# MLP phase: the ragged last pair of intermediate columns computes its gate and up remainders in one shared matmul product

A Trainium2 kernel in raw Bass, reviewed for correctness before it was run.

## The reference

~~~python
import numpy as np
import jax
import jax.numpy as jnp
def _softmax(x, axis=-1):
    return jax.nn.softmax(x, axis=axis)
def _gelu(x):
    return jax.nn.gelu(x, approximate=True)
def _silu(x):
    return jax.nn.silu(x)
def _sigmoid(x):
    return jax.nn.sigmoid(x)
def _layernorm(x, axis=-1, eps=1e-05):
    m = jnp.mean(x, axis=axis, keepdims=True)
    v = jnp.var(x, axis=axis, keepdims=True)
    return (x - m) / jnp.sqrt(v + eps)
def _scatter_add(tgt, idx, src, axis=0):
    return tgt.at[idx].add(src)
def _segment_sum(src, seg, n):
    return jax.ops.segment_sum(src, seg, n)
kernel_name = 'mk_seq_postln_d1_jaxref_r4_d7de12'
def setup_inputs(seed: int=0):
    np.random.seed(seed)
    _w = jnp.asarray
    def _L0_attn_setup():
        import jax, jax.numpy as jnp
        import numpy as np
        H = 1024
        D = H // 4
        key = jax.random.key(seed)
        k1, k2, k3, k4, k5 = jax.random.split(key, 5)
        x = jax.random.normal(k1, (4, 1024, H), dtype=jnp.float32)
        s_in = 1.0 / np.sqrt(H)
        Wqkv = jax.random.normal(k2, (H, 3 * D), dtype=jnp.float32) * s_in
        bqkv = jax.random.normal(k3, (3 * D,), dtype=jnp.float32) * 0.01
        Wo = jax.random.normal(k4, (D, H), dtype=jnp.float32) * (1.0 / np.sqrt(D))
        bo = jax.random.normal(k5, (H,), dtype=jnp.float32) * 0.01
        return {'x': x, 'Wqkv': Wqkv, 'bqkv': bqkv, 'Wo': Wo, 'bo': bo}
    _L0_attn_in = _L0_attn_setup()
    def _L0_ffn_setup():
        import jax, jax.numpy as jnp
        import numpy as np
        HID = 1024
        INTER = 2752
        BITS = 4
        PACK = 8
        MAXQ = 15
        GROUP = 128
        def _dequant(qweight, scales, qzeros, g_idx):
            shifts = jnp.arange(PACK, dtype=jnp.uint32) * BITS
            qw = qweight.astype(jnp.uint32)
            w = (qw[:, None, :] >> shifts[None, :, None] & MAXQ).reshape(-1, qweight.shape[1])
            qz = qzeros.astype(jnp.uint32)
            z = ((qz[:, :, None] >> shifts[None, None, :] & MAXQ) + 1).reshape(qzeros.shape[0], -1)
            s = scales[g_idx]
            return (w.astype(scales.dtype) - z[g_idx].astype(scales.dtype)) * s
        key = jax.random.key(seed)
        ks = jax.random.split(key, 16)
        def qw(k, K, N):
            return jax.random.randint(k, (K // PACK, N), 0, 2147483647, dtype=jnp.int32)
        def qz(k, G, N):
            return jax.random.randint(k, (G, N // PACK), 0, 2147483647, dtype=jnp.int32)
        def sc(k, G, N):
            return jax.random.uniform(k, (G, N), jnp.float32, 0.001, 0.01)
        Gk = HID // GROUP
        Gd = INTER // GROUP
        return {'x': jax.random.normal(ks[0], (4, 512, HID), jnp.float32), 'gate_qweight': qw(ks[1], HID, INTER), 'gate_scales': sc(ks[2], Gk, INTER), 'gate_qzeros': qz(ks[3], Gk, INTER), 'gate_g_idx': (jnp.arange(HID) // GROUP).astype(jnp.int32), 'up_qweight': qw(ks[4], HID, INTER), 'up_scales': sc(ks[5], Gk, INTER), 'up_qzeros': qz(ks[6], Gk, INTER), 'up_g_idx': (jnp.arange(HID) // GROUP).astype(jnp.int32), 'down_qweight': qw(ks[7], INTER, HID), 'down_scales': sc(ks[8], Gd, HID), 'down_qzeros': qz(ks[9], Gd, HID), 'down_g_idx': (jnp.arange(INTER) // GROUP).astype(jnp.int32)}
    _L0_ffn_in = _L0_ffn_setup()
    _d = {'L0_attn_x': _L0_attn_in['x'], 'L0_attn_Wqkv': _L0_attn_in['Wqkv'], 'L0_attn_bqkv': _L0_attn_in['bqkv'], 'L0_attn_Wo': _L0_attn_in['Wo'], 'L0_attn_bo': _L0_attn_in['bo'], 'L0_ffn_gate_qweight': _L0_ffn_in['gate_qweight'], 'L0_ffn_gate_scales': _L0_ffn_in['gate_scales'], 'L0_ffn_gate_qzeros': _L0_ffn_in['gate_qzeros'], 'L0_ffn_gate_g_idx': _L0_ffn_in['gate_g_idx'], 'L0_ffn_up_qweight': _L0_ffn_in['up_qweight'], 'L0_ffn_up_scales': _L0_ffn_in['up_scales'], 'L0_ffn_up_qzeros': _L0_ffn_in['up_qzeros'], 'L0_ffn_up_g_idx': _L0_ffn_in['up_g_idx'], 'L0_ffn_down_qweight': _L0_ffn_in['down_qweight'], 'L0_ffn_down_scales': _L0_ffn_in['down_scales'], 'L0_ffn_down_qzeros': _L0_ffn_in['down_qzeros'], 'L0_ffn_down_g_idx': _L0_ffn_in['down_g_idx']}
    _x0 = _d['L0_attn_x']
    _d['L0_attn_x'] = jax.random.normal(jax.random.fold_in(jax.random.key(seed), 1), (1, 2048, 1024), dtype=_x0.dtype)
    del _x0
    return _d
def reference(L0_attn_x, L0_attn_Wqkv, L0_attn_bqkv, L0_attn_Wo, L0_attn_bo, L0_ffn_gate_qweight, L0_ffn_gate_scales, L0_ffn_gate_qzeros, L0_ffn_gate_g_idx, L0_ffn_up_qweight, L0_ffn_up_scales, L0_ffn_up_qzeros, L0_ffn_up_g_idx, L0_ffn_down_qweight, L0_ffn_down_scales, L0_ffn_down_qzeros, L0_ffn_down_g_idx):
    def _L0_attn_ref(x, Wqkv, bqkv, Wo, bo):
        import jax, jax.numpy as jnp
        import numpy as np
        H = 1024
        D = H // 4
        B, S, C = x.shape
        d = C // 4
        qkv = jnp.einsum('bsc,cf->bsf', x, Wqkv) + bqkv
        qkv = qkv.reshape(B, S, 3, d)
        q, k, v = (qkv[:, :, 0], qkv[:, :, 1], qkv[:, :, 2])
        scale = 1.0 / jnp.sqrt(jnp.float32(d)).astype(x.dtype)
        attn = jnp.einsum('bqd,bkd->bqk', q, k) * scale
        attn = jax.nn.softmax(attn, axis=-1)
        out = jnp.einsum('bqk,bkd->bqd', attn, v)
        return jnp.einsum('bqd,dc->bqc', out, Wo) + bo
    def _L0_ffn_ref(x, gate_qweight, gate_scales, gate_qzeros, gate_g_idx, up_qweight, up_scales, up_qzeros, up_g_idx, down_qweight, down_scales, down_qzeros, down_g_idx):
        import jax, jax.numpy as jnp
        import numpy as np
        HID = 1024
        INTER = 2752
        BITS = 4
        PACK = 8
        MAXQ = 15
        GROUP = 128
        def _dequant(qweight, scales, qzeros, g_idx):
            shifts = jnp.arange(PACK, dtype=jnp.uint32) * BITS
            qw = qweight.astype(jnp.uint32)
            w = (qw[:, None, :] >> shifts[None, :, None] & MAXQ).reshape(-1, qweight.shape[1])
            qz = qzeros.astype(jnp.uint32)
            z = ((qz[:, :, None] >> shifts[None, None, :] & MAXQ) + 1).reshape(qzeros.shape[0], -1)
            s = scales[g_idx]
            return (w.astype(scales.dtype) - z[g_idx].astype(scales.dtype)) * s
        Wg = _dequant(gate_qweight, gate_scales, gate_qzeros, gate_g_idx)
        Wu = _dequant(up_qweight, up_scales, up_qzeros, up_g_idx)
        Wd = _dequant(down_qweight, down_scales, down_qzeros, down_g_idx)
        xf = x.reshape(-1, x.shape[-1])
        h = jax.nn.silu(xf @ Wg) * (xf @ Wu)
        out = h @ Wd
        return out.reshape(x.shape[:-1] + (Wd.shape[1],))
    x = L0_attn_x
    x = _layernorm(x + _L0_attn_ref(x, L0_attn_Wqkv, L0_attn_bqkv, L0_attn_Wo, L0_attn_bo), axis=-1)
    x = _layernorm(x + _L0_ffn_ref(x, L0_ffn_gate_qweight, L0_ffn_gate_scales, L0_ffn_gate_qzeros, L0_ffn_gate_g_idx, L0_ffn_up_qweight, L0_ffn_up_scales, L0_ffn_up_qzeros, L0_ffn_up_g_idx, L0_ffn_down_qweight, L0_ffn_down_scales, L0_ffn_down_qzeros, L0_ffn_down_g_idx), axis=-1)
    return x
_drawn_inputs = setup_inputs
def setup_inputs(seed=0):
    import zlib
    import numpy as np
    out = dict(_drawn_inputs(seed))
    spreads = {}
    factors = {'L0_attn_bqkv': 4.418, 'L0_attn_bo': 4.74}
    for name, (base, spread) in spreads.items():
        noise = np.random.default_rng([zlib.crc32(name.encode()), seed]).standard_normal(out[name].shape)
        drawn = base * np.exp(spread * noise) if base else spread * noise
        out[name] = jnp.asarray(drawn.astype(out[name].dtype))
    for name, factor in factors.items():
        out[name] = (out[name] * factor).astype(out[name].dtype)
    return out
~~~

## The kernel before

This version passed the check below.

Parts that the change does not touch are left out, as marked.

~~~python
import numpy as np
import concourse.bass as bass
from concourse import mybir
from concourse.alu_op_type import AluOpType as ALU
ACT = mybir.ActivationFunctionType
F32 = mybir.dt.float32
F32R = mybir.dt.float32r
BF16 = mybir.dt.bfloat16
I32 = mybir.dt.int32
AX_X = mybir.AxisListType.X
P = 128
BANK = 512
TOKENS, HID, HEAD, INTER = 2048, 1024, 256, 2752
PACK, BITS = 8, 4
EPS = 1e-5
CHUNK = 512
CHUNKS = TOKENS // CHUNK
TT = CHUNK // P
KT = HID // P
HT = HEAD // P
NKEY = TOKENS // P
KB = TOKENS // BANK
NH = HID // BANK
HALF = TOKENS // 2
HALVES = TOKENS // HALF
HC = HALF // BANK
HTT = HALF // P
PAIR = 2 * P
PAIRS = -(-INTER // PAIR)
INTER_PAD = PAIRS * PAIR
GROUPS_IN = HID // 128
GROUPS_DOWN = INTER // 128
BLOCKS = PAIRS + 1
ROW_IN = PAIR + PAIR // 2
ROW_DOWN = HID + HID // 2
QUAD = 4
UNIT = QUAD * PAIR
assert UNIT == HID and QUAD * ROW_IN == ROW_DOWN
SBUF_FIRST = 16512
class Map:
    def __init__(self, nc, at):
        self.nc, self.at = nc, at
    def put(self, name, shape, dtype):
        t = self.nc.alloc_sbuf_tensor_at(name, shape, dtype, offset=self.at)
        self.at += -(-int(np.prod(shape[1:])) * (2 if dtype == BF16 else 4) // 32) * 32
        assert self.at <= self.nc.sbuf_usable_end, (name, self.at)
        return t
class Steps:
    def __init__(self, eng, sem, value):
        self.eng, self.sem, self.value = eng, sem, value
    def mark(self, ins):
# ... lines 52 to 55 left out
def wait_apart(eng, keep, sem, value):
    value = value if isinstance(value, int) else eng.to_reg(value)
    eng.wait_ge(keep["const"], 3)
    eng.wait_ge(sem, value)
def three_pass(pe, out, lhs, rhs, first, last):
    pe.matmul(out, lhs[0], rhs[0], start=first, stop=False)
    pe.matmul(out, lhs[0], rhs[1], start=False, stop=False)
    return pe.matmul(out, lhs[1], rhs[0], start=False, stop=last)
def phase_qkv(nc, d, ps, keep, sem):
    m = Map(nc, keep["end"])
# ... lines 66 to 68 left out
    x_f32 = m.put("a_x_f32", [P, KT, CHUNK], F32)
    x_hi = m.put("a_x_hi", [P, KT, CHUNK], F32R)
    x_lo = m.put("a_x_lo", [P, KT, CHUNK], F32R)
    q_hl = m.put("a_q_hl", [P, 2, HT, CHUNK], F32R)
    v_f32 = m.put("a_v_f32", [P, TT, HEAD], F32)
# ... lines 74 to 84 left out
    zbf["up"] = m.put("a_zbf_up", [P, INTER_PAD], BF16)
    assert m.at <= keep["end"] + 4 * KT * 3 * HEAD
    tab_in, tab_out, z_done = sem("a_tab_in"), sem("a_tab_out"), sem("a_z_done")
    k_hi, k_lo, v_hi, v_lo = keep["k_hi"], keep["k_lo"], keep["v_hi"], keep["v_lo"]
# ... lines 89 to 91 left out
    q_out = sem("a_q_out")
    whi_done, wlo_done = sem("a_whi_done"), sem("a_wlo_done")
    xhi_done, xlo_done = sem("a_xhi_done"), sem("a_xlo_done")
    x_used = sem("a_x_used")
    qk_ready, v_ready = sem("a_qk_ready"), sem("a_v_ready")
# ... lines 97 to 127 left out
    with nc.Block() as block:
        @block.sync
        def _(sp):
# ... lines 131 to 135 left out
            def chunk(c, fetch):
                if fetch:
                    for k in range(KT):
                        sp.wait_ge(xlo_done, KT * c + k + 1)
                        sp.dma_start(x_f32[:, k, :], x_src[k][:, bass.ts(c + 1, CHUNK)]).then_inc(x_in[k], 16)
                sp.wait_ge(qklo_done, 4 * c + 4 + 2)
# ... lines 142 to 152 left out
        def _(pool):
# ... lines 154 to 156 left out
            for name in ("gate", "up"):
                tab = d["table_" + name].rearrange("(g b) w -> g b w", b=BLOCKS)
                src = d["scales_" + name].rearrange("g (b n) -> g b n", n=PAIR)
                pool.dma_start(tab[:, 0:PAIRS, 0:PAIR], src).then_inc(tab_out, 16)
                pool.dma_start(tab[:, PAIRS:BLOCKS, 0:PAIR], src[:, 0:1, :]).then_inc(tab_out, 16)
            pool.dma_start(d["table_down"][:, 0:HID], d["scales_down"]).then_inc(tab_out, 16)
            pool.memset(keep["ident"][:, :], 0.0).then_inc(keep["const"], 1)
# ... lines 164 to 167 left out
            for n, name in enumerate(("gate", "up")):
                pool.wait_ge(z_done, n + 1)
                tab = d["table_" + name].rearrange("(g b) w -> g b w", b=BLOCKS)
                src = zbf[name][0:GROUPS_IN, :].bitcast(F32).rearrange("g (b n) -> g b n", n=PAIR // 2)
                pool.dma_start(tab[:, 0:PAIRS, PAIR:ROW_IN], src).then_inc(tab_out, 16)
                pool.dma_start(tab[:, PAIRS:BLOCKS, PAIR:ROW_IN], src[:, 0:1, :]).then_inc(tab_out, 16)
            pool.wait_ge(z_done, 3)
            pool.dma_start(d["table_down"][:, HID:ROW_DOWN], zbf["down"][0:GROUPS_DOWN, 0:HID].bitcast(F32)
# ... lines 176 to 178 left out
        def _(act):
            for k in range(KT):
                act.wait_ge(w_in[k], 16)
                act.activation(w_hi[:, k, :], w_f32[:, k, :], ACT.Copy).then_inc(whi_done, 1)
                act.wait_ge(x_in[k], 16)
                act.activation(x_hi[:, k, :], x_f32[:, k, :], ACT.Copy).then_inc(xhi_done, 1)
            act.wait_ge(bias_in, 32)
            def chunk(c, fetch):
# ... lines 187 to 194 left out
                if fetch:
                    for k in range(KT):
# ... lines 197 to 199 left out
                        else:
                            act.wait_ge(v_ready, TT * c + TT)
                        act.activation(x_hi[:, k, :], x_f32[:, k, :], ACT.Copy).then_inc(xhi_done, 1)
                for t in range(TT):
                    act.wait_ge(v_done, TT * c + TT + t + 1)
                    act.activation(v_hi[:, bass.ds(c * TT + t, 1), :].rearrange("p a h -> p (a h)"),
                                   v_f32[:, t, :], ACT.Copy).then_inc(vhi_done, 1)
            act.sem_inc(q_out, 16)
            with act.Fori(0, CHUNKS - 1) as c:
# ... lines 209 to 211 left out
        def _(dve):
            dve.sem_inc(qklo_done, 4)
            dve.sem_inc(v_done, TT)
            for k in range(KT):
                dve.wait_ge(whi_done, k + 1)
                dve.tensor_tensor(w_lo[:, k, :], w_f32[:, k, :], w_hi[:, k, :].bitcast(F32), ALU.subtract
                                  ).then_inc(wlo_done, 1)
                dve.wait_ge(xhi_done, k + 1)
                dve.tensor_tensor(x_lo[:, k, :], x_f32[:, k, :], x_hi[:, k, :].bitcast(F32), ALU.subtract
                                  ).then_inc(xlo_done, 1)
            dve.wait_ge(tab_in, 16 * 6)
            dve.wait_ge(wlo_done, KT)
            step = Steps(dve, sem("a_step"), 0)
            unpack_zeros(dve, step)
            form_rows(dve, step)
            dve.wait_ge(bias_in, 32)
            def chunk(c, fetch):
                for f in range(4):
# ... lines 230 to 234 left out
                    dve.scalar_tensor_tensor(out=lo, in0=ps[:, f, :], scalar=bias_col[:, f:f + 1], in1=hi.bitcast(F32),
                                             op0=ALU.add, op1=ALU.subtract).then_inc(qklo_done, 1)
                if fetch:
                    for k in range(KT):
                        dve.wait_ge(xhi_done, KT * (c + 1) + k + 1)
                        dve.tensor_tensor(x_lo[:, k, :], x_f32[:, k, :], x_hi[:, k, :].bitcast(F32), ALU.subtract
                                          ).then_inc(xlo_done, 1)
                for t in range(TT):
                    dve.wait_ge(v_ready, TT * c + t + 1)
# ... lines 244 to 256 left out
        def _(pe):
            with pe.Fori(0, CHUNKS) as c:
                for k in range(KT):
                    pe.wait_ge(wlo_done, k + 1)
                    pe.wait_ge(xlo_done, KT * c + k + 1)
                    for f in range(4):
                        if k == 0:
# ... lines 264 to 267 left out
                        if k == KT - 1:
                            mm.then_inc(qk_ready, 1)
                for k in range(KT):
                    for t in range(TT):
# ... lines 272 to 276 left out
                        if k == KT - 1 and t < TT - 1:
                            mm.then_inc(v_ready, 1)
                    mm.then_inc(x_used if k < KT - 1 else v_ready, 1)
def layer_norm_steps(dve, keep, x, stats, mv, step, var_done):
    for h in range(NH):
# ... lines 282 to 285 left out
def phase_attention(nc, d, ps, keep, sem, feed):
# ... lines 287 to 291 left out
    RING = 4
# ... lines 293 to 317 left out
    with nc.Block() as block:
# ... lines 319 to 342 left out
        def _(pool):
            rows = Steps(pool, feed.row_step, 0)
            feed.first_rows(pool, rows)
            rows.wait()
            for u in (GA, GB):
                feed.gather(pool, u)
# ... lines 349 to 360 left out
        def _(act):
            act.wait_ge(wo_in, 32)
            for h in range(HT):
                act.activation(wo_hi[:, h, :], wo_f32[:, h, :], ACT.Copy).then_inc(wohi_done, 1)
            def chunk(c, fetch):
                for t in range(TT):
# ... lines 367 to 375 left out
                for k in range(NKEY):
                    act.wait_ge(pt_ready, NKEY * c + k + 1)
                    if k >= RING:
                        act.wait_ge(pv_done, (NKEY - 1) * c + k - RING + 1)
                    act.activation(pt_hi[:, k % RING, :], ps[:, k % 2, :], ACT.Copy).then_inc(pthi_done, 1)
                for h in range(HT):
                    act.wait_ge(o_ready, c + 1)
                    act.activation(o_hi[:, h, :], ps[:, 2 + h, :], ACT.Copy).then_inc(ohi_done, 1)
            with act.Fori(0, CHUNKS - 1) as c:
                chunk(c, True)
            chunk(CHUNKS - 1, False)
        @block.vector
        def _(dve):
# ... lines 389 to 393 left out
            def low(c, k):
                dve.wait_ge(pthi_done, NKEY * c + k + 1)
                dve.tensor_tensor(pt_lo[:, k % RING, :], ps[:, k % 2, :], pt_hi[:, k % RING, :].bitcast(F32),
                                  ALU.subtract).then_inc(ptlo_done, 1)
            def add(j, t):
                dve.wait_ge(proj_ready, TT * j + t + 1)
# ... lines 400 to 446 left out
            FIRST, STEPS = TT + 1, 2 * TT + 1
# ... lines 448 to 460 left out
        def _(pe):
            def project(j, t):
                for n in range(NH):
                    for h in range(HT):
                        lhs = [o[:, h, t * P:(t + 1) * P] for o in (o_hi, o_lo)]
                        rhs = [w[:, h, n * BANK:(n + 1) * BANK] for w in (wo_hi, wo_lo)]
                        mm = three_pass(pe, ps[:, NH * t + n, :], lhs, rhs, h == 0, h == HT - 1)
                mm.then_inc(proj_ready, 1)
            def chunk(c):
                first = isinstance(c, int)
# ... lines 471 to 474 left out
                for t in range(TT):
# ... lines 476 to 479 left out
                    for b in range(KB):
                        for h in range(HT):
                            lhs = [q_hl[:, s, h, t * P:(t + 1) * P] for s in range(2)]
                            rhs = [k[:, h, b * BANK:(b + 1) * BANK] for k in (k_hi, k_lo)]
                            mm = three_pass(pe, ps[:, KB * (t % 2) + b, :], lhs, rhs, h == 0, h == HT - 1)
                    mm.then_inc(scores_ready, 1)
                if not first:
                    for t in range(TT):
# ... lines 488 to 502 left out
                for k in range(NKEY):
                    pe.wait_ge(ptlo_done, NKEY * c + k + 1)
                    for h in range(HT):
                        lhs = [v[:, k, h * P:(h + 1) * P] for v in (v_hi, v_lo)]
                        rhs = [pt[:, k % RING, :] for pt in (pt_hi, pt_lo)]
                        mm = three_pass(pe, ps[:, 2 + h, :], lhs, rhs, k == 0, k == NKEY - 1)
                    mm.then_inc(pv_done if k < NKEY - 1 else o_ready, 1)
                    if k + 2 < NKEY:
                        turn(k + 2)
# ... lines 512 to 522 left out
UNITS = 6
GATES = {GA: (0, 0), GB: (0, 1), UA: (1, 0), UB: (1, 1)}
SZ_SLOT = (1, 2, 0, 1, 2, 0)
SZ_FIRST, SZ_PAIR = (128, 64, 64), (128, 80, 80)
SZ_WITH = (16, 16, 64, 80, 80, 128)
PRO = 4
def unit(g, u):
    return g * UNITS + (PRO + u)
class Feed:
    def __init__(self, nc, d, keep, sem):
# ... lines 533 to 543 left out
        self.silu = m.put("f_silu", [P, 2 * HC, BANK], F32)
        self.x_ring = self.silu[:, :, :].rearrange("p (s n) t -> p s (n t)", s=2)
        self.cur_in = m.put("f_cur_in", [P, 2, KT], I32)
        self.cur_dn = m.put("f_cur_dn", [P, 2], I32)
# ... lines 548 to 554 left out
        self.row_step, self.unit_step = sem("f_row_step"), sem("f_unit_step")
        self.w_made, self.wlo_done = sem("f_w_made"), sem("f_wlo_done")
        self.qdn_src = d["q_down"].rearrange("(t r) n -> t r n", r=P // PACK)
        self.x1_tiles = d["x1_scratch"].rearrange("(h n p) c -> h n p c", h=HALVES, p=P)
# ... lines 559 to 569 left out
    def gather(self, pool, u):
        slot = SZ_SLOT[u]
        if u in GATES:
            w, quad = GATES[u]
            table, width = self.d[("table_gate", "table_up")[w]], ROW_IN
            rows = [self.cur_in[:, w, k:k + 1] for k in range(QUAD * quad, QUAD * quad + QUAD)]
        else:
            table, width, rows = self.d["table_down"], ROW_DOWN, [self.cur_dn[:, u:u + 1]]
        for i, row in enumerate(rows):
            pool.indirect_dma_start(out=self.sz[slot][:, i * width:(i + 1) * width], out_offset=None, in_=table,
                                    in_offset=bass.IndirectOffsetOnAxis(ap=row, axis=0)).then_inc(self.sz_in[slot], 16)
    def unpack(self, dve, g, u):
        n, slot, s = unit(g, u), u % 2, SZ_SLOT[u]
        step = Steps(dve, self.unit_step, n * 2)
        val, sz = self.wt[:, slot, :], self.sz[s]
        if not (isinstance(n, int) and n < 2):
            dve.wait_ge(self.wlo_done, n - 1)
        if u in GATES:
            w, quad = GATES[u]
            dve.wait_ge(self.qin_in[w], (g + 1) * 16 + 16)
            for i in range(QUAD):
                ins = dve.tensor_scalar(val.bitcast(I32)[:, i * PAIR:(i + 1) * PAIR], self.q_in[:, w, :],
                                        BITS * (QUAD * quad + i), 15, ALU.logical_shift_right, ALU.bitwise_and)
            ints = val.bitcast(I32).rearrange("p (i n) -> p i n", i=QUAD)
            val = val.rearrange("p (i n) -> p i n", i=QUAD)
            scale = sz.rearrange("p (i w) -> p i w", i=QUAD)[:, :, 0:PAIR]
            zero = sz.bitcast(BF16).rearrange("p (i w) -> p i w", i=QUAD)[:, :, 2 * PAIR:3 * PAIR]
        else:
            dve.wait_ge(self.qdn_in[u], g * 16 + 16)
            ins = dve.tensor_scalar(val.bitcast(I32), self.q_dn[:, u, :], self.shift[:, 0:1], 15,
# ... lines 600 to 603 left out
        dve.wait_ge(self.sz_in[s], g * SZ_PAIR[s] + (SZ_FIRST[s] + SZ_WITH[u]))
        step.mark(dve.tensor_tensor(val, ints, zero, ALU.subtract))
        step.wait()
        dve.tensor_tensor(val, val, scale, ALU.mult).then_inc(self.w_made, 1)
def phase_mlp(nc, d, ps, keep, sem, feed):
    m = Map(nc, keep["end_const"])
    x_hi, x_lo = m.put("c_x_hi", [P, KT, HALF], F32R), m.put("c_x_lo", [P, KT, HALF], F32R)
    acc = m.put("c_acc", [P, HTT, HID], F32)
    in_hi, in_lo = m.put("c_in_hi", [P, 2, KT, PAIR], F32R), m.put("c_in_lo", [P, 2, KT, PAIR], F32R)
    dn_hi, dn_lo = m.put("c_dn_hi", [P, 2, HID], F32R), m.put("c_dn_lo", [P, 2, HID], F32R)
    h_hi, h_lo = m.put("c_h_hi", [P, 2, HALF], F32R), m.put("c_h_lo", [P, 2, HALF], F32R)
    stats = m.put("c_stats", [P, HTT, NH, 6], F32)
    mv, var_eps, rstd = m.put("c_mv", [P, HTT, 2], F32), m.put("c_var_eps", [P, HTT], F32), m.put("c_rstd", [P, HTT], F32)
    neg_mean = m.put("c_neg_mean", [P, HTT], F32)
    assert m.at <= feed.start
    silu, x_ring, wt = feed.silu, feed.x_ring, feed.wt
    spare = [t.rearrange("p (s k) n -> p s (k n)", s=2).bitcast(F32) for t in (in_hi[:, 1, :, :], in_lo[:, 1, :, :])]
    x0_tiles = [t[:, s, :] for t in (x_ring, *spare, dn_hi[:, :, :].bitcast(F32)) for s in range(2)]
    x0_in = [sem(f"c_x0_in{t}") for t in range(HTT)]
    ring_in, sz_in, row_step, unit_step, w_made, wlo_done = (
        feed.ring_in, feed.sz_in, feed.row_step, feed.unit_step, feed.w_made, feed.wlo_done)
    acc_in = [sem(f"c_acc_in{t}") for t in range(HTT)]
    out_done = [sem(f"c_out_done{t}") for t in range(HTT)]
    ln_step, eps_step, whi_done = sem("c_ln_step"), sem("c_eps_step"), sem("c_whi_done")
    xt_ready, xhi_done, xlo_done = sem("c_xt_ready"), sem("c_xhi_done"), sem("c_xlo_done")
    gate_ready, up_ready = sem("c_gate_ready"), sem("c_up_ready")
    down_ready = sem("c_down_ready")
    silu_done, h_made, hhi_done, hlo_done = sem("c_silu_done"), sem("c_h_made"), sem("c_hhi_done"), sem("c_hlo_done")
    acc_done = sem("c_acc_done")
    var_done, rstd_done, x2_done = sem("c_var_done"), sem("c_rstd_done"), sem("c_x2_done")
    BLK = 2 * HC
    DN = HTT * NH
    XT = HTT * 2
    assert BLK == 4 and DN == 16
    x1_tiles = d["x1_scratch"].rearrange("(h n p) c -> h n p c", h=HALVES, p=P)
    out_tiles = d["out"].rearrange("(h n p) c -> h n p c", h=HALVES, p=P)
    def halves(eng, body):
        for h in range(HALVES):
            with eng.Fori(0, PAIRS - 1) as p:
                body(h, p, p + h * PAIRS, False)
            body(h, PAIRS - 1, h * PAIRS + PAIRS - 1, True)
            yield h
    def more(h, last):
        return not (last and h == HALVES - 1)
    with nc.Block() as block:
        @block.sync
        def _(sp):
            def body(h, p, g, last):
                if more(h, last):
                    for t in range(2):
                        sp.wait_ge(unit_step, unit(g, DN0 + t) * 2 + 1)
                        feed.load_dn(sp, t, p + 1)
                    sp.wait_ge(unit_step, unit(g, GB) * 2 + 1)
                    feed.load_in(sp, 0, p + 2)
                    if last:
                        sp.wait_ge(hlo_done, g * BLK + 2 * BLK)
                        for t in range(HTT):
                            if t >= 2:
                                sp.wait_ge(xt_ready, XT * (h + 1) + 2 * (t - 2) + 2)
                            feed.load_ring(sp, h + 1, t)
                    sp.wait_ge(unit_step, unit(g, UB) * 2 + 1)
                    feed.load_in(sp, 1, p + 2)
            for t in range(2, HTT):
                sp.dma_start(x0_tiles[t], x1_tiles[0, t]).then_inc(x0_in[t], 16)
# ... lines 668 to 684 left out
        def _(pool):
            def body(h, p, g, last):
                def fetch(u):
                    wait_apart(pool, keep, w_made, unit(g, u) - 2)
                    feed.gather(pool, u)
                step = Steps(pool, row_step, g * 2 + (h + 1))
# ... lines 691 to 693 left out
                step.wait()
                fetch(DN0)
                fetch(DN1)
                wait_apart(pool, keep, sz_in[0], g * SZ_PAIR[0] + SZ_FIRST[0])
                step.mark(pool.tensor_scalar(feed.cur_in[:, :, :], feed.cur_in[:, :, :], 1.0, None, ALU.add))
                step.wait()
                if more(h, last):
                    for u in (GA, GB, UA, UB):
                        fetch(u)
# ... lines 703 to 705 left out
            for h in halves(pool, body):
# ... lines 707 to 711 left out
                for t in range(HTT):
                    pool.wait_ge(var_done, HTT * h + t + 1)
                    step.mark(pool.tensor_scalar(var_eps[:, t:t + 1], mv[:, t, 1:2], EPS, None, ALU.add))
                    step.mark(pool.tensor_scalar(neg_mean[:, t:t + 1], mv[:, t, 0:1], -1.0, None, ALU.mult))
                    step.wait()
                    step.mark(pool.tensor_tensor(out=rstd[:, t:t + 1], in0=var_eps[:, t:t + 1],
                                                 in1=keep["minus_half"][:, 0:1], op=ALU.pow))
                    step.wait()
                    pool.tensor_tensor(out=neg_mean[:, t:t + 1], in0=neg_mean[:, t:t + 1], in1=rstd[:, t:t + 1],
                                       op=ALU.mult).then_inc(rstd_done, 1)
        @block.scalar
        def _(act):
            def in_hi_unit(n, w, half):
                out = in_hi[:, w, QUAD * half:QUAD * (half + 1), :].rearrange("p i n -> p (i n)")
                act.wait_ge(w_made, n + 1)
                act.activation(out, wt[:, half, :], ACT.Copy).then_inc(whi_done, 1)
            def x_hi_quad(h, k, bank):
                act.wait_ge(xt_ready, XT * h + k + 1)
                t, quad = k // 2, k % 2
                act.activation(x_hi[:, QUAD * quad:QUAD * (quad + 1), t * P:(t + 1) * P],
                               ps[:, bank, :].rearrange("p (i t) -> p i t", t=P), ACT.Copy).then_inc(xhi_done, 1)
            def body(h, p, g, last):
                for b in range(BLK):
                    act.wait_ge(gate_ready, g * BLK + b + 1)
                    act.wait_ge(hlo_done, g * BLK + b + 1)
                    act.activation(silu[:, b, :], ps[:, b, :], ACT.Silu).then_inc(silu_done, 1)
                    if b < 2:
                        act.wait_ge(w_made, unit(g, DN0 + b) + 1)
                        act.wait_ge(down_ready, g * DN + DN)
                        act.activation(dn_hi[:, b, :], wt[:, b, :], ACT.Copy).then_inc(whi_done, 1)
                def h_high(b):
                    act.wait_ge(h_made, g * BLK + BLK + b + 1)
                    act.activation(h_hi[:, b // HC, (b % HC) * BANK:(b % HC + 1) * BANK], silu[:, b, :], ACT.Copy
                                   ).then_inc(hhi_done, 1)
                if more(h, last):
                    act.wait_ge(gate_ready, g * BLK + BLK)
                    in_hi_unit(unit(g, GA), 0, 0)
                h_high(0)
                if more(h, last):
                    in_hi_unit(unit(g, GB), 0, 1)
                for b in range(1, BLK):
                    h_high(b)
                turned = last and h < HALVES - 1
                if last:
                    for t in range(HTT + 1):
                        if turned and t < HTT:
                            for k in (2 * t, 2 * t + 1):
                                x_hi_quad(h + 1, k, x_bank(k))
                        if t:
                            act.wait_ge(rstd_done, HTT * h + t)
                            act.activation(acc[:, t - 1, :], acc[:, t - 1, :], ACT.Identity, scale=rstd[:, t - 1:t],
                                           bias=neg_mean[:, t - 1:t]).then_inc(x2_done, 1)
                if more(h, last):
                    act.wait_ge(up_ready, g * BLK + BLK)
                    in_hi_unit(unit(g, UA), 1, 0)
                    in_hi_unit(unit(g, UB), 1, 1)
            act.sem_inc(h_made, BLK)
            act.sem_inc(hlo_done, BLK)
            in_hi_unit(0, 0, 0)
            in_hi_unit(1, 0, 1)
            for k in range(XT):
                x_hi_quad(0, k, x0_bank(k))
            in_hi_unit(2, 1, 0)
# ... lines 775 to 778 left out
                pass
        @block.vector
        def _(dve):
            def w_low(n, slot, hi, lo):
                dve.wait_ge(whi_done, n + 1)
                dve.tensor_tensor(lo, wt[:, slot, :], hi.bitcast(F32), ALU.subtract).then_inc(wlo_done, 1)
            def in_low(n, w, half):
                hi, lo = (t[:, w, QUAD * half:QUAD * (half + 1), :].rearrange("p i n -> p (i n)") for t in (in_hi, in_lo))
                w_low(n, half, hi, lo)
            def x_low_quad(h, k, bank):
                dve.wait_ge(xhi_done, XT * h + k + 1)
                t, quad = k // 2, k % 2
                hi, lo = (x[:, QUAD * quad:QUAD * (quad + 1), t * P:(t + 1) * P] for x in (x_hi, x_lo))
                dve.tensor_tensor(lo, ps[:, bank, :].rearrange("p (i t) -> p i t", t=P), hi.bitcast(F32), ALU.subtract
                                  ).then_inc(xlo_done, 1)
            def body(h, p, g, last):
                turned = last and h < HALVES - 1
                step = Steps(dve, ln_step, HTT * h)
                def h_make(b):
                    dve.wait_ge(up_ready, g * BLK + b + 1)
                    dve.wait_ge(silu_done, g * BLK + b + 1)
                    dve.tensor_tensor(silu[:, b, :], silu[:, b, :], ps[:, 4 + b, :], ALU.mult).then_inc(h_made, 1)
                def h_low(b):
                    dve.wait_ge(hhi_done, g * BLK + b + 1)
                    hi, lo = (t[:, b // HC, (b % HC) * BANK:(b % HC + 1) * BANK] for t in (h_hi, h_lo))
                    dve.tensor_tensor(lo, silu[:, b, :], hi.bitcast(F32), ALU.subtract).then_inc(hlo_done, 1)
                def add(n):
                    t, b = n // NH, n % NH
                    part = acc[:, t, b * BANK:(b + 1) * BANK]
                    dve.wait_ge(down_ready, g * DN + DN + n + 1)
                    if b == 0:
                        dve.wait_ge(acc_in[t], 16 * (h + 1))
                    bank = (4 * t + b) % 8 if turned else n % 8
                    dve.tensor_tensor(part, ps[:, bank, :], part, ALU.add).then_inc(acc_done, 1)
                def add_tile(t):
                    for n in range(NH * t, NH * t + NH):
                        add(n)
                    if turned:
                        for k in (2 * t, 2 * t + 1):
                            x_low_quad(h + 1, k, x_bank(k))
                    if last:
                        dve.wait_ge(acc_done, g * DN + DN + NH * (t + 1))
                        layer_norm_steps(dve, keep, acc[:, t, :], stats[:, t, :, :], mv[:, t, :], step, var_done)
                feed.unpack(dve, g, DN0)
                feed.unpack(dve, g, DN1)
                w_low(unit(g, DN0), 0, dn_hi[:, 0, :], dn_lo[:, 0, :])
                w_low(unit(g, DN1), 1, dn_hi[:, 1, :], dn_lo[:, 1, :])
                if more(h, last):
                    feed.unpack(dve, g, GA)
                h_make(0)
                if more(h, last):
                    in_low(unit(g, GA), 0, 0)
                    feed.unpack(dve, g, GB)
                h_make(1)
                h_low(0)
                if more(h, last):
                    in_low(unit(g, GB), 0, 1)
                h_low(1)
                h_make(2)
                h_low(2)
                h_make(3)
                h_low(3)
                if more(h, last):
                    if turned:
                        for t in range(HTT):
                            add_tile(t)
                    feed.unpack(dve, g, UA)
                    if not turned:
                        add_tile(0)
                        add_tile(1)
                    in_low(unit(g, UA), 1, 0)
                    feed.unpack(dve, g, UB)
                    if not turned:
                        add_tile(2)
                        add_tile(3)
                    in_low(unit(g, UB), 1, 1)
                    for t in range(4, 0 if turned else HTT):
                        add_tile(t)
                else:
                    for t in range(HTT):
                        add_tile(t)
            dve.sem_inc(acc_done, DN)
            in_low(0, 0, 0)
            in_low(1, 0, 1)
            for k in range(XT):
                x_low_quad(0, k, x0_bank(k))
            feed.unpack(dve, -1, UA)
            in_low(2, 1, 0)
            feed.unpack(dve, -1, UB)
            in_low(3, 1, 1)
            for h in halves(dve, body):
                pass
        @block.tensor
        def _(pe):
            def turn(h, k, bank):
                t, quad = k // 2, k % 2
                src = x0_tiles[t] if h == 0 else x_ring[:, t % 2, :]
                if quad == 0:
                    if h == 0 and t >= 2:
                        pe.wait_ge(x0_in[t], 16)
                    else:
                        pe.wait_ge(ring_in[t % 2], 16 * (1 if h == 0 else HTT // 2 * (h - 1) + t // 2 + 2))
                cols = src.rearrange("p (r i) -> p i r", i=PACK)
                for i in range(QUAD):
                    tr = pe.transpose(ps[:, bank, i * P:(i + 1) * P], cols[:, QUAD * quad + i, :], keep["ident"][:, :])
                tr.then_inc(xt_ready, 1)
            def body(h, p, g, last):
                turned = last and h < HALVES - 1
                for w, ready in ((0, gate_ready), (1, up_ready)):
                    for j in range(2):
                        for c in range(HC):
                            b = HC * j + c
                            pe.wait_ge(acc_done, g * DN + 8 + 4 * w + b + 1)
                            for i in range(KT):
                                if i == 0 and b < HC and w == 0:
                                    pe.wait_ge(xlo_done, XT * h + 2 * TT * (c + 1))
                                if b == 0 and i % QUAD == 0:
                                    pe.wait_ge(wlo_done, g * UNITS + 2 * w + i // QUAD + 1)
                                cols, toks = slice(j * P, (j + 1) * P), slice(c * BANK, (c + 1) * BANK)
                                mm = three_pass(pe, ps[:, 4 * w + b, :], (in_hi[:, w, i, cols], in_lo[:, w, i, cols]),
                                                (x_hi[:, i, toks], x_lo[:, i, toks]), i == 0, i == KT - 1)
                            mm.then_inc(ready, 1)
                pe.wait_ge(wlo_done, unit(g, DN1) + 1)
                for t in range(HTT):
                    if t % TT == 0:
                        pe.wait_ge(hlo_done, g * BLK + BLK + HC + t // TT + 1)
                    for b in range(NH):
                        n, e = NH * t + b, 4 * t + b if turned else NH * t + b
                        bank = e % 8
                        if e < 4:
                            pe.wait_ge(silu_done, g * BLK + bank + 1)
                        elif e < 8:
                            pe.wait_ge(h_made, g * BLK + BLK + bank - 4 + 1)
                        else:
                            pe.wait_ge(acc_done, g * DN + DN + (n - 4 if turned else n - 8) + 1)
                        for j in range(2):
                            toks, cols = slice(t * P, (t + 1) * P), slice(b * BANK, (b + 1) * BANK)
                            mm = three_pass(pe, ps[:, bank, :], (h_hi[:, j, toks], h_lo[:, j, toks]),
                                            (dn_hi[:, j, cols], dn_lo[:, j, cols]), j == 0, j == 1)
                        mm.then_inc(down_ready, 1)
                    if turned:
                        for k in (2 * t, 2 * t + 1):
                            if t == 0:
                                pe.wait_ge(silu_done, g * BLK + x_bank(k) + 1)
                            elif t == 1:
                                pe.wait_ge(h_made, g * BLK + BLK + x_bank(k) - 4 + 1)
                            else:
                                pe.wait_ge(xlo_done, XT * (h + 1) + k - 4 + 1)
                            turn(h + 1, k, x_bank(k))
            pe.sem_inc(down_ready, DN)
            for k in range(XT):
                if k >= 8:
                    pe.wait_ge(xlo_done, k - 4 + 1)
                turn(0, k, x0_bank(k))
            for h in halves(pe, body):
                if h < HALVES - 1:
                    pe.wait_ge(acc_done, DN * PAIRS * (h + 1) + 14)
                    pe.wait_ge(xlo_done, XT * (h + 1) + 14)
def x0_bank(k):
    return k if k < 8 else 4 + k % 4
def x_bank(k):
    return (4 * (k // 2) + 2 + k % 2) % 8
def build(nc, d, out):
    d["out"] = out
    sems = {}
    def sem(name):
        sems[name] = nc.alloc_semaphore(name)
        return sems[name]
    d["q_scratch"] = nc.dram_tensor("q_scratch", (CHUNKS, P, 2 * HT * CHUNK), F32).ap()
    d["x1_scratch"] = nc.dram_tensor("x1_scratch", (TOKENS, HID), F32).ap()
    d["table_gate"] = nc.dram_tensor("table_gate", (GROUPS_IN * BLOCKS, ROW_IN), F32).ap()
    d["table_up"] = nc.dram_tensor("table_up", (GROUPS_IN * BLOCKS, ROW_IN), F32).ap()
    d["table_down"] = nc.dram_tensor("table_down", (GROUPS_DOWN, ROW_DOWN), F32).ap()
# ... lines 952 to 964 left out
    with nc.psum_tensor("ps", [P, 8, BANK], F32) as ps:
# ... lines 966 to 969 left out
def _blocks(a, wrap):
    out = np.zeros((P, PAIRS, PAIR), a.dtype)
    out.reshape(P, INTER_PAD)[:, :INTER] = a
    out = out.transpose(1, 0, 2)
    return np.ascontiguousarray(np.concatenate([out, out[:wrap]]))
def _wide(a, n, axis):
    shape = list(a.shape)
    shape[axis] = n
    out = np.zeros(shape, a.dtype)
    out[tuple(slice(0, s) for s in a.shape)] = a
    return out
def kernel(**inputs):
    import concourse.bacc as bacc
    from concourse.bass_utils import run_bass_kernel_spmd
    a = {k.removeprefix("L0_"): np.asarray(v) for k, v in inputs.items()}
    x = a["attn_x"].reshape(TOKENS, HID)
    q_down = _wide(a["ffn_down_qweight"], (PAIRS + 1) * PAIR // PACK, 0)
    q_down[PAIRS * PAIR // PACK:] = q_down[:PAIR // PACK]
    arrays = {
        "x": x,
# ... lines 990 to 1007 left out
        "shift": np.tile(np.arange(0, 32, BITS, dtype=np.int32), P // PACK).reshape(P, 1),
# ... lines 1009 to 1011 left out
    d = {k: nc.dram_tensor(k, v.shape, mybir.dt.from_np(v.dtype), kind="ExternalInput").ap() for k, v in arrays.items()}
    out = nc.dram_tensor("out", (TOKENS, HID), F32, kind="ExternalOutput").ap()
# ... lines 1014 to 1017 left out
~~~

## The change

INTER is 2752, so the second half of the last column pair holds only 64 real columns for gate and for up. The change copies gate's 64 remaining weight columns (high and low parts) into the padding columns of the up tile. One product per token bank then yields up on partitions 0-63 and gate on partitions 64-127, in place of two half-empty products. SiLU, the multiply, the high/low split and the down projection work on 64 rows for that half; the shared product saves tensor-engine time in each half of the tokens.

~~~diff
--- before.py
+++ after.py
@@ -26,8 +26,10 @@
 HC = HALF // BANK
 HTT = HALF // P
 PAIR = 2 * P
 PAIRS = -(-INTER // PAIR)
+REST = INTER % P
+assert 0 < REST <= P // 2 and (INTER - REST) // P % 2
 INTER_PAD = PAIRS * PAIR
 GROUPS_IN = HID // 128
 GROUPS_DOWN = INTER // 128
 BLOCKS = PAIRS + 1
@@ -626,8 +628,9 @@
     out_done = [sem(f"c_out_done{t}") for t in range(HTT)]
     ln_step, eps_step, whi_done = sem("c_ln_step"), sem("c_eps_step"), sem("c_whi_done")
     xt_ready, xhi_done, xlo_done = sem("c_xt_ready"), sem("c_xhi_done"), sem("c_xlo_done")
     gate_ready, up_ready = sem("c_gate_ready"), sem("c_up_ready")
+    rest_moved = sem("c_rest_moved")
     down_ready = sem("c_down_ready")
     silu_done, h_made, hhi_done, hlo_done = sem("c_silu_done"), sem("c_h_made"), sem("c_hhi_done"), sem("c_hlo_done")
     acc_done = sem("c_acc_done")
     var_done, rstd_done, x2_done = sem("c_var_done"), sem("c_rstd_done"), sem("c_x2_done")
@@ -642,8 +645,10 @@
             with eng.Fori(0, PAIRS - 1) as p:
                 body(h, p, p + h * PAIRS, False)
             body(h, PAIRS - 1, h * PAIRS + PAIRS - 1, True)
             yield h
+    def shared(last, b):
+        return last and b >= HC
     def more(h, last):
         return not (last and h == HALVES - 1)
     with nc.Block() as block:
         @block.sync
@@ -730,19 +735,28 @@
                 t, quad = k // 2, k % 2
                 act.activation(x_hi[:, QUAD * quad:QUAD * (quad + 1), t * P:(t + 1) * P],
                                ps[:, bank, :].rearrange("p (i t) -> p i t", t=P), ACT.Copy).then_inc(xhi_done, 1)
             def body(h, p, g, last):
+                if last:
+                    act.wait_ge(whi_done, unit(g, DN0))
+                    act.activation(in_hi[:, 1, :, P + P // 2:PAIR], in_hi[:, 0, :, P:P + P // 2].bitcast(F32), ACT.Copy
+                                   ).then_inc(rest_moved, 1)
                 for b in range(BLK):
                     act.wait_ge(gate_ready, g * BLK + b + 1)
                     act.wait_ge(hlo_done, g * BLK + b + 1)
-                    act.activation(silu[:, b, :], ps[:, b, :], ACT.Silu).then_inc(silu_done, 1)
+                    if shared(last, b):
+                        act.activation(silu[0:REST, b, :], ps[P // 2:P // 2 + REST, b, :], ACT.Silu
+                                       ).then_inc(silu_done, 1)
+                    else:
+                        act.activation(silu[:, b, :], ps[:, b, :], ACT.Silu).then_inc(silu_done, 1)
                     if b < 2:
                         act.wait_ge(w_made, unit(g, DN0 + b) + 1)
                         act.wait_ge(down_ready, g * DN + DN)
                         act.activation(dn_hi[:, b, :], wt[:, b, :], ACT.Copy).then_inc(whi_done, 1)
                 def h_high(b):
                     act.wait_ge(h_made, g * BLK + BLK + b + 1)
-                    act.activation(h_hi[:, b // HC, (b % HC) * BANK:(b % HC + 1) * BANK], silu[:, b, :], ACT.Copy
+                    rows = slice(0, REST if shared(last, b) else P)
+                    act.activation(h_hi[rows, b // HC, (b % HC) * BANK:(b % HC + 1) * BANK], silu[rows, b, :], ACT.Copy
                                    ).then_inc(hhi_done, 1)
                 if more(h, last):
                     act.wait_ge(gate_ready, g * BLK + BLK)
                     in_hi_unit(unit(g, GA), 0, 0)
@@ -796,13 +810,16 @@
                 step = Steps(dve, ln_step, HTT * h)
                 def h_make(b):
                     dve.wait_ge(up_ready, g * BLK + b + 1)
                     dve.wait_ge(silu_done, g * BLK + b + 1)
-                    dve.tensor_tensor(silu[:, b, :], silu[:, b, :], ps[:, 4 + b, :], ALU.mult).then_inc(h_made, 1)
+                    rows, bank = (slice(0, REST), b) if shared(last, b) else (slice(0, P), 4 + b)
+                    dve.tensor_tensor(silu[rows, b, :], silu[rows, b, :], ps[rows, bank, :], ALU.mult
+                                      ).then_inc(h_made, 1)
                 def h_low(b):
                     dve.wait_ge(hhi_done, g * BLK + b + 1)
-                    hi, lo = (t[:, b // HC, (b % HC) * BANK:(b % HC + 1) * BANK] for t in (h_hi, h_lo))
-                    dve.tensor_tensor(lo, silu[:, b, :], hi.bitcast(F32), ALU.subtract).then_inc(hlo_done, 1)
+                    rows = slice(0, REST if shared(last, b) else P)
+                    hi, lo = (t[rows, b // HC, (b % HC) * BANK:(b % HC + 1) * BANK] for t in (h_hi, h_lo))
+                    dve.tensor_tensor(lo, silu[rows, b, :], hi.bitcast(F32), ALU.subtract).then_inc(hlo_done, 1)
                 def add(n):
                     t, b = n // NH, n % NH
                     part = acc[:, t, b * BANK:(b + 1) * BANK]
                     dve.wait_ge(down_ready, g * DN + DN + n + 1)
@@ -818,8 +835,12 @@
                             x_low_quad(h + 1, k, x_bank(k))
                     if last:
                         dve.wait_ge(acc_done, g * DN + DN + NH * (t + 1))
                         layer_norm_steps(dve, keep, acc[:, t, :], stats[:, t, :, :], mv[:, t, :], step, var_done)
+                if last:
+                    dve.wait_ge(wlo_done, unit(g, DN0))
+                    dve.tensor_copy(in_lo[:, 1, :, P + P // 2:PAIR], in_lo[:, 0, :, P:P + P // 2].bitcast(F32)
+                                    ).then_inc(rest_moved, 1)
                 feed.unpack(dve, g, DN0)
                 feed.unpack(dve, g, DN1)
                 w_low(unit(g, DN0), 0, dn_hi[:, 0, :], dn_lo[:, 0, :])
                 w_low(unit(g, DN1), 1, dn_hi[:, 1, :], dn_lo[:, 1, :])
@@ -883,44 +904,53 @@
                     tr = pe.transpose(ps[:, bank, i * P:(i + 1) * P], cols[:, QUAD * quad + i, :], keep["ident"][:, :])
                 tr.then_inc(xt_ready, 1)
             def body(h, p, g, last):
                 turned = last and h < HALVES - 1
+                def product(w, j, c, ready, bank):
+                    pe.wait_ge(acc_done, g * DN + 8 + bank + 1)
+                    for i in range(KT):
+                        if i == 0 and j == 0 and w == 0:
+                            pe.wait_ge(xlo_done, XT * h + 2 * TT * (c + 1))
+                        if j == 0 and c == 0 and i % QUAD == 0:
+                            pe.wait_ge(wlo_done, g * UNITS + 2 * w + i // QUAD + 1)
+                        cols, toks = slice(j * P, (j + 1) * P), slice(c * BANK, (c + 1) * BANK)
+                        mm = three_pass(pe, ps[:, bank, :], (in_hi[:, w, i, cols], in_lo[:, w, i, cols]),
+                                        (x_hi[:, i, toks], x_lo[:, i, toks]), i == 0, i == KT - 1)
+                    mm.then_inc(ready, 1)
                 for w, ready in ((0, gate_ready), (1, up_ready)):
-                    for j in range(2):
+                    for j in range(1 if last else 2):
                         for c in range(HC):
-                            b = HC * j + c
-                            pe.wait_ge(acc_done, g * DN + 8 + 4 * w + b + 1)
-                            for i in range(KT):
-                                if i == 0 and b < HC and w == 0:
-                                    pe.wait_ge(xlo_done, XT * h + 2 * TT * (c + 1))
-                                if b == 0 and i % QUAD == 0:
-                                    pe.wait_ge(wlo_done, g * UNITS + 2 * w + i // QUAD + 1)
-                                cols, toks = slice(j * P, (j + 1) * P), slice(c * BANK, (c + 1) * BANK)
-                                mm = three_pass(pe, ps[:, 4 * w + b, :], (in_hi[:, w, i, cols], in_lo[:, w, i, cols]),
-                                                (x_hi[:, i, toks], x_lo[:, i, toks]), i == 0, i == KT - 1)
-                            mm.then_inc(ready, 1)
+                            product(w, j, c, ready, 4 * w + HC * j + c)
+                if last:
+                    pe.wait_ge(rest_moved, 2 * (h + 1))
+                    for c in range(HC):
+                        product(1, 1, c, gate_ready, HC + c)
+                    pe.sem_inc(up_ready, HC)
                 pe.wait_ge(wlo_done, unit(g, DN1) + 1)
                 for t in range(HTT):
                     if t % TT == 0:
                         pe.wait_ge(hlo_done, g * BLK + BLK + HC + t // TT + 1)
                     for b in range(NH):
                         n, e = NH * t + b, 4 * t + b if turned else NH * t + b
                         bank = e % 8
-                        if e < 4:
+                        if e < 4 and shared(last, bank):
+                            pe.wait_ge(h_made, g * BLK + BLK + bank + 1)
+                        elif e < 4:
                             pe.wait_ge(silu_done, g * BLK + bank + 1)
                         elif e < 8:
                             pe.wait_ge(h_made, g * BLK + BLK + bank - 4 + 1)
                         else:
                             pe.wait_ge(acc_done, g * DN + DN + (n - 4 if turned else n - 8) + 1)
                         for j in range(2):
                             toks, cols = slice(t * P, (t + 1) * P), slice(b * BANK, (b + 1) * BANK)
-                            mm = three_pass(pe, ps[:, bank, :], (h_hi[:, j, toks], h_lo[:, j, toks]),
-                                            (dn_hi[:, j, cols], dn_lo[:, j, cols]), j == 0, j == 1)
+                            rows = slice(0, REST if shared(last, HC * j) else P)
+                            mm = three_pass(pe, ps[:, bank, :], (h_hi[rows, j, toks], h_lo[rows, j, toks]),
+                                            (dn_hi[rows, j, cols], dn_lo[rows, j, cols]), j == 0, j == 1)
                         mm.then_inc(down_ready, 1)
                     if turned:
                         for k in (2 * t, 2 * t + 1):
                             if t == 0:
-                                pe.wait_ge(silu_done, g * BLK + x_bank(k) + 1)
+                                pe.wait_ge(h_made, g * BLK + BLK + x_bank(k) + 1)
                             elif t == 1:
                                 pe.wait_ge(h_made, g * BLK + BLK + x_bank(k) - 4 + 1)
                             else:
                                 pe.wait_ge(xlo_done, XT * (h + 1) + k - 4 + 1)
~~~

## The check

The check is the build for the chip, then a run in the instruction-level simulator with its race detector on. The run must end, and the outputs must be finite and agree with the reference within bounds. The ways it can end:

A. it passes
B. a data race: two accesses to the same memory (SBUF, PSUM or DRAM) that nothing orders, a PSUM bank conflict among them
C. a semaphore race: a wait that different increments can meet, or an increment or clear that is not ordered with a wait and can change what the wait sees
D. deadlock or hang: instructions wait on each other for ever, whether the build finds the cycle, the simulator stops, or the run times out
E. NaN or inf turns up in an output or on the way
F. wrong values: finite, but they differ from the reference by more than the check allows
G. a read of memory that was never written or still holds another tile's data, or an access out of bounds
H. the build refuses the kernel: no space, an operand or instruction that the hardware rules do not allow, or a check of the builder such as low-precision accumulation
I. the chip stops the program with an error

## The review, before the run

**Unit numbers.** `unit(g, u)` is 6g + 4 + u. The prologue uses units 0 to 3 for GA, GB, UA, UB of trip -1, so DN0 = 0, DN1 = 1, GA = 2, GB = 3, UA = 4, UB = 5. For last trip g, the up tile's second quad is unit 6g+3. Both new copies wait for the count 6g+4.

**Least trusted: `in_hi[:, 1, :, 192:256]`.** ACT writes it at the start of the last body, after `act.wait_ge(whi_done, unit(g, DN0))`. That wait covers only ACT's own earlier writes.

The same bytes have another reader. In the preceding body DVE runs `in_low(unit(g, UB), 1, 1)`. Its `w_low` reads all of `in_hi[:, 1, 4:8, :]`, padding columns included, after `whi_done >= 6g+4`. ACT's copy waits for that same count, so both are released by one event. The overlap is k = 4..7, columns 192..255, on all partitions.

- For the read to come first, ACT would need something DVE increments after `in_low(UB)`, such as `wlo_done >= 6g+4`. ACT's last DVE-fed wait is `w_made` for UB, incremented by the unpack, which precedes `in_low(UB)`.
- For the copy to come first, DVE would have to wait on it, but the copy increments only `rest_moved`, which only PE waits for.

Neither order is enforced. DVE runs `add_tile(2)` and `add_tile(3)` between `unpack(UB)` and `in_low(UB)`, so the copy may well land before the read. The low part would then be formed against gate weights in the padding. The result survives, because DVE later overwrites `in_lo[:, 1, :, 192:256]` with its own copy. Correct values do not order the accesses. The Trainium skill's architecture overview says engines run independently and unsynchronised access to shared memory is a hazard. It occurs for g = 10 and g = 21.

**The DVE copy.** It waits `wlo_done >= 6g+4`, its own last low-part write. PE finished the previous up tile before ACT refilled it (`act.wait_ge(up_ready, ...)`). Safe.

**`rest_moved`.** Two increments per half, and PE waits for `2 * (h + 1)`, which needs both. Safe.

**Ready counts.** `gate_ready` gets 2 + 2 and `up_ready` gets 2 plus `pe.sem_inc(up_ready, HC)`, so later trips keep their bases. The plain increment is not attached to a matmul. The skill's PSUM page warns that such an increment may precede matmul completion. For b = 2, 3, `h_make` also waits `silu_done`, which follows the shared product's `gate_ready`. ACT has waited `gate_ready` for b = 3 before it refills the up tile. The remaining doubt is whether `up_ready` for b = 0, 1 could be met early; that needs the plain increment to overtake earlier matmul increments.

**PSUM.** Shared products use banks 2 and 3 after their `acc_done` waits. Down output into those banks now waits `h_made` for `bank + 1`, covering both the SiLU read and the multiply. The turned transposes into banks 2 and 3 use the same stronger wait. Banks 6 and 7 are unused by up here. Their old readers, adds 14 and 15, precede `h_make(2)` and `h_make(3)` on DVE. Safe given in-order completion.

**Shapes and uninitialised reads.** REST = 64 and 21 full tiles is odd, so the assertion holds. ACT reads partitions 64-127 and writes 0-63; DVE and down matmuls use rows 0-63 on both operands. No row above 63 of the short half is consumed.

**Numerics.** Copied weights are already rounded to F32R, so copying again keeps them. The 64 dropped rows are padding.

**Deadlock.** Both copies start their bodies and depend only on finished weight preparation. PE's shared products wait on those copies and older adds. No cycle found.

Chances: A 8%, B 80%, C 6%, D 1%, E 1%, F 1%, G 1%, H 2%, I 0%.

Forecast: B

## The result

The version failed with a data race.

~~~text
RaceCondition: Single-core race (core 0)
WRITE(c_in_hi_2406) without proper synchronization with prior op READ(c_in_hi_2406) which is DVE instruction #956, but this WRITE is only synchronized with DVE instructions through #951.
Prior Instruction I-3732 : DVE TensorTensor wait:S[c_whi_done]>=R[DVE_tmp_3729] out=[dt.float32r@c_in_lo_2407_set+3072:[[4096, 128], [1, 1024]]] in=[dt.float32@f_wt_930_set+1024:[[2048, 128], [1, 1024]], dt.float32@c_in_hi_2406_set+3072:[[4096, 128], [1, 1024]]] op=AluOpType.subtract  update:S[f_wlo_done]++1
Current Instruction I-3239 : ACT Activation wait:S[c_whi_done]>=64 out=[dt.float32r@c_in_hi_2406_set+2240:[[4096, 128], [256, 8], [1, 64]]] in=[dt.float32@c_in_hi_2406_set+128:[[4096, 128], [256, 8], [1, 64]], 0, 1, 0] func=ActivationFunctionType.Copy  update:S[c_rest_moved]++1
~~~

## The repair

A later version passed the same check. Against the failing version:

~~~diff
--- before.py
+++ after.py
@@ -731,40 +731,44 @@
                 act.wait_ge(w_made, n + 1)
                 act.activation(out, wt[:, half, :], ACT.Copy).then_inc(whi_done, 1)
             def x_hi_quad(h, k, bank):
                 act.wait_ge(xt_ready, XT * h + k + 1)
                 t, quad = k // 2, k % 2
                 act.activation(x_hi[:, QUAD * quad:QUAD * (quad + 1), t * P:(t + 1) * P],
                                ps[:, bank, :].rearrange("p (i t) -> p i t", t=P), ACT.Copy).then_inc(xhi_done, 1)
             def body(h, p, g, last):
                 if last:
-                    act.wait_ge(whi_done, unit(g, DN0))
+                    act.wait_ge(wlo_done, unit(g, DN0))
                     act.activation(in_hi[:, 1, :, P + P // 2:PAIR], in_hi[:, 0, :, P:P + P // 2].bitcast(F32), ACT.Copy
                                    ).then_inc(rest_moved, 1)
+                gates = g * BLK - h * HC
                 for b in range(BLK):
-                    act.wait_ge(gate_ready, g * BLK + b + 1)
+                    if shared(last, b):
+                        act.wait_ge(up_ready, g * BLK + b + 1)
+                    else:
+                        act.wait_ge(gate_ready, gates + b + 1)
                     act.wait_ge(hlo_done, g * BLK + b + 1)
                     if shared(last, b):
                         act.activation(silu[0:REST, b, :], ps[P // 2:P // 2 + REST, b, :], ACT.Silu
                                        ).then_inc(silu_done, 1)
                     else:
                         act.activation(silu[:, b, :], ps[:, b, :], ACT.Silu).then_inc(silu_done, 1)
                     if b < 2:
                         act.wait_ge(w_made, unit(g, DN0 + b) + 1)
                         act.wait_ge(down_ready, g * DN + DN)
                         act.activation(dn_hi[:, b, :], wt[:, b, :], ACT.Copy).then_inc(whi_done, 1)
                 def h_high(b):
                     act.wait_ge(h_made, g * BLK + BLK + b + 1)
                     rows = slice(0, REST if shared(last, b) else P)
                     act.activation(h_hi[rows, b // HC, (b % HC) * BANK:(b % HC + 1) * BANK], silu[rows, b, :], ACT.Copy
                                    ).then_inc(hhi_done, 1)
                 if more(h, last):
-                    act.wait_ge(gate_ready, g * BLK + BLK)
+                    act.wait_ge(gate_ready, gates + (HC if last else BLK))
                     in_hi_unit(unit(g, GA), 0, 0)
                 h_high(0)
                 if more(h, last):
                     in_hi_unit(unit(g, GB), 0, 1)
                 for b in range(1, BLK):
                     h_high(b)
                 turned = last and h < HALVES - 1
                 if last:
                     for t in range(HTT + 1):
@@ -917,20 +921,19 @@
                                         (x_hi[:, i, toks], x_lo[:, i, toks]), i == 0, i == KT - 1)
                     mm.then_inc(ready, 1)
                 for w, ready in ((0, gate_ready), (1, up_ready)):
                     for j in range(1 if last else 2):
                         for c in range(HC):
                             product(w, j, c, ready, 4 * w + HC * j + c)
                 if last:
                     pe.wait_ge(rest_moved, 2 * (h + 1))
                     for c in range(HC):
-                        product(1, 1, c, gate_ready, HC + c)
-                    pe.sem_inc(up_ready, HC)
+                        product(1, 1, c, up_ready, HC + c)
                 pe.wait_ge(wlo_done, unit(g, DN1) + 1)
                 for t in range(HTT):
                     if t % TT == 0:
                         pe.wait_ge(hlo_done, g * BLK + BLK + HC + t // TT + 1)
                     for b in range(NH):
                         n, e = NH * t + b, 4 * t + b if turned else NH * t + b
                         bank = e % 8
                         if e < 4 and shared(last, bank):
                             pe.wait_ge(h_made, g * BLK + BLK + bank + 1)
~~~

## Which parts matter

Each of these was run through the same check:

- only the part of the repair at lines 926 to 927 (from `product(1, 1, c, gate_ready, HC + c)`) of the failing version: failed with a data race, as before
- the repair without its part at lines 761 to 761 (from `act.wait_ge(gate_ready, g * BLK + BLK)`) of the failing version: deadlocked ("DeadlockException: Deadlock detected! / simulate(): machine quiescent with 18 timeline(s) still parked — deadlock: /   core 0 I-2508: parked on SemWait { wait: SyncWait { sync_type: semaphore, id: 151, ant_name: Some("f_unit_step"), wait_mode: sem_ge_imm, wait_value: Some(135), wait_reg: None }, receive_overhead_ns: 0 }")

## Why

**The fault.** ACT's new copy at the top of the last body is guarded by a semaphore that ACT itself increments:

`act.wait_ge(whi_done, unit(g, DN0))`

`whi_done` counts high parts that ACT has written. It does not say whether DVE has finished reading them. DVE reads each high part in `w_low`, after `dve.wait_ge(whi_done, n + 1)`, and reports the end of that read on `wlo_done`.

**The numbers.** `unit(g, u)` is 6g + 4 + u. The message shows ACT waiting for 64, so 6g + 4 = 64 and g = 10. This is the last trip of the first half, since PAIRS is 11.

The copy writes at `c_in_hi_2406_set+2240`, which is 2048 + 192: the up tile, columns 192 to 255, all eight k. The earlier read starts at +3072, which is 2048 + 4·256, and spans 1024 elements: the up tile, k = 4 to 7, all columns. That is `in_low(unit(g, UB), 1, 1)` of the body before, g = 9. Its unit is 63, so it also waits for `whi_done` to reach 64. One event releases both instructions. They overlap in columns 192 to 255 of k = 4 to 7.

**Why ACT knows DVE only through #951.** The last DVE event that ACT waits for is `act.wait_ge(w_made, n + 1)` inside `in_hi_unit` for UB. The multiply at the end of `feed.unpack(dve, g, UB)` raises it. Between that multiply and `in_low(UB)` DVE runs `add_tile(2)` and `add_tile(3)`, four adds. Counting #951 as the multiply and #952 to #955 as the adds puts `in_low(UB)` at #956, which agrees with the message if waits carry no number.

**What removes it.** The repair makes ACT wait with `act.wait_ge(wlo_done, unit(g, DN0))`. DVE raises `wlo_done` once per low part, in order, so 64 includes unit 63. The copy can then start only after the read is complete. This is a real ordering edge, so it cures the race. It closes no cycle: the read needs `whi_done` at 64, and ACT supplied that in the previous body.

**The other lines.** The shared product's increment moves from `gate_ready` to `up_ready`, and `pe.sem_inc(up_ready, HC)` goes. Alone, that part still ended in the same kind of data race, so it does not touch this fault.

The move does force the new `gate_ready` bases. After it, `gate_ready` holds 40 + 2 = 42 at the end of PE's gate products for g = 10. With the old `act.wait_ge(gate_ready, g * BLK + BLK)` kept, ACT asks for 44 before `in_hi_unit(unit(g, GA), 0, 0)`.

- In ACT's order, the GA high part (unit 66) comes after that wait.
- In DVE's order, `in_low(unit(g, GA), 0, 0)` needs that high part and comes before `feed.unpack(dve, g, GB)`.
- In SP's order, the wait for `unit(g, GB) * 2 + 1` = 67·2 + 1 = 135 comes before the next load.

So SP waits for DVE, DVE for ACT, and ACT for PE's next `gate_ready`. That increment lies in the following half's body, behind the current body's down products, which need DVE's later low parts. The printed `f_unit_step` wait of 135 agrees.

**Not settled.** The `wlo_done` line alone was not run. Whether the plain increment would have been reported next, or would ever be met too early, is not shown. The same missing order at g = 21 follows from the code, but no run shows it.

## On a chip

By the code, this race would most likely leave the result unchanged: if ACT's copy lands first, only the low part of the padding columns is formed wrongly, and DVE's later `dve.tensor_copy(in_lo[:, 1, :, P + P // 2:PAIR], ...)` overwrites it before PE passes `rest_moved`. Nothing was run on a chip. The Trainium skill ("Trainium Architecture — The Big Picture") calls unsynchronised concurrent access to shared memory a real hazard in general.

## The review in hindsight

The review named the fault and chose the right letter. The deciding step was to ask what the guard counts: "That wait covers only ACT's own earlier writes." It then looked for another reader of the same bytes, found `in_low(unit(g, UB), 1, 1)`, and showed that both instructions are released at `whi_done >= 6g+4`.

It tried both orders and found neither enforced. It placed ACT's last knowledge of DVE at `w_made` for UB, which fits the #951 in the message. It also named `wlo_done >= 6g+4`, which is the wait the repair uses. It kept the value question apart from the ordering question: "Correct values do not order the accesses."

The doubt about the plain `pe.sem_inc(up_ready, HC)` was left open for b = 0 and 1. The runs do not close it either; the repair removes that line. The statement that the race also occurs at g = 21 follows from the code but was not run.

## What to carry to other kernels

When a change writes again into a buffer that is already filled, list every earlier reader of those bytes, padding included, and check that the write is ordered after each of them, for example by a wait on the semaphore that the reader raises when it is done. A semaphore that no engine but the writing one raises tells it nothing about another engine's reads beyond what it had already waited for. When an increment moves from one semaphore to another, recount every wait on both: here one wait left at its old base turned the repair into a deadlock.
